# A change to a kernel

A Trainium2 kernel in raw Bass. Each change is traced through the code before it is run; then its result is given, and at the end why.

## The inputs

From the reference program:

~~~python
kernel_name = 'mk_gps_d1_gnn_r32_48c606'
~~~

The reference program's inputs, by name, type and shape:

~~~text
x: float32 [3125, 256]
src: int32 [50000]
dst: int32 [50000]
L0_gnn_W: float32 [256, 256]
L0_gnn_b: float32 [256]
L0_gnn_a_src: float32 [1, 8, 32]
L0_gnn_a_trg: float32 [1, 8, 32]
L0_mix_w_qkv: float32 [768, 256, 5]
L0_mix_bn_gamma: float32 [768]
L0_mix_bn_beta: float32 [768]
L0_mix_w_dw: float32 [768, 1, 5]
L0_mix_w_pw: float32 [768, 32, 1]
L0_mix_w_res: float32 [256, 512, 1]
L0_mix_b_res: float32 [256]
L0_ffn_Wr: float32 [256, 8]
L0_ffn_br: float32 [8]
L0_ffn_W1: float32 [8, 256, 256]
L0_ffn_b1: float32 [8, 256]
L0_ffn_g1: float32 [8, 256]
L0_ffn_be1: float32 [8, 256]
L0_ffn_m1: float32 [8, 256]
L0_ffn_v1: float32 [8, 256]
L0_ffn_W2: float32 [8, 256, 256]
L0_ffn_b2: float32 [8, 256]
L0_ffn_g2: float32 [8, 256]
L0_ffn_be2: float32 [8, 256]
L0_ffn_m2: float32 [8, 256]
L0_ffn_v2: float32 [8, 256]
L0_ffn_Wo: float32 [8, 256, 256]
L0_ffn_bo: float32 [8, 256]
~~~

## The kernel

This version passes the check below. Parts that the changes do not touch are left out, as marked.

~~~python
import itertools
import math
from contextlib import ExitStack
import numpy as np
import concourse.bass as bass
from concourse import mybir
F32 = mybir.dt.float32
F32R = mybir.dt.float32r
BF16 = mybir.dt.bfloat16
I32 = mybir.dt.int32
I16 = mybir.dt.int16
ALU = mybir.AluOpType
ACT = mybir.ActivationFunctionType
AX = mybir.AxisListType
P = 128
# ... lines 16 to 18 left out
KC = F // P
H = 8
DH = F // H
NT = -(-N // P)
LASTN = N - (NT - 1) * P
# ... lines 24 to 30 left out
OC = 512
NX = 8
# ... lines 33 to 49 left out
XT = 8
# ... lines 51 to 65 left out
BLOCKS = 7
BLOCK_TILES = [NT // BLOCKS + (i < NT % BLOCKS) for i in range(BLOCKS)]
FIRST_TILE = [sum(BLOCK_TILES[:b]) for b in range(BLOCKS)]
STEPS = [(e, i) for i in range(BLOCKS) for e in range(2)] + [(e, i) for e in range(2, NX) for i in range(BLOCKS)]
RAMP = 2 * BLOCKS
SHARE = RAMP + 1
FIRST_STEP = {e: STEPS.index((e, 0)) for e in range(NX)}
LAST_STEP = {e: STEPS.index((e, BLOCKS - 1)) for e in range(NX)}
SPLIT = {FIRST_STEP[e] - 2 + m: (e, m) for e in range(2, NX) for m in range(3)}
HALVES = [[(t, min(2, FIRST_TILE[b] + BLOCK_TILES[b] - t)) for t in range(FIRST_TILE[b], FIRST_TILE[b] + BLOCK_TILES[b], 2)]
          for b in range(BLOCKS)]
# ... lines 77 to 85 left out
PIECES = HALVES[0] + list(zip(FIRST_TILE[1:], BLOCK_TILES[1:]))
STRIP = 32
STRIPS = P // STRIP
TURNS = -(-NT // STRIPS)
MAXB = 512
def columns(b):
    left = N - FIRST_TILE[b] * P
    return min(BLOCK_TILES[b] * P, left + left % 2)
NARROW = len(STEPS) - 2
def pieces(n):
    tiles = list(range(BLOCK_TILES[STEPS[n][1]]))
# ... lines 97 to 100 left out
def cut(start, size):
    return slice(start, start + size) if isinstance(start, int) else bass.ds(start, size)
def need(eng, sem, count):
    if count > 0:
        eng.wait_ge(sem, count)
# ... lines 106 to 112 left out
def program(nc, a, out):
    with ExitStack() as ctx:
        def sb(name, shape, dt=F32):
            return ctx.enter_context(nc.sbuf_tensor(name, shape, dt))
        def sem(name):
            return ctx.enter_context(nc.semaphore(name))
        table = nc.dram_tensor("projected_rows", [NPAD, ROW], F32, kind="Internal").ap()
        dst16 = nc.dram_tensor("targets16", [NG * EG], I16, kind="Internal").ap()
        bank = [ctx.enter_context(nc.psum_tensor(f"bank{i}", [P, 512], F32)) for i in range(8)]
        b_q, b_k, b_v, b_o, b_z, b_hte = bank[:6]
        b_seg = bank[6:8]
        with ExitStack() as late:
            def late_sb(name, columns_, dt=F32R):
                return late.enter_context(nc.sbuf_tensor(name, [P, columns_], dt))
            late_sb("under_rows", KC * NPAD, F32)
            even = [late_sb(f"even{i}", KC * MAXB) for i in range(2)]
            late_sb("under_rows_8", 8 * ROW - 2 * KC * MAXB, F32)
# ... lines 130 to 137 left out
            hid_all = [late_sb(f"hid{i}", KC * MAXB, F32) for i in range(2)]
            hil_all = [late_sb(f"hil{i}", KC * MAXB) for i in range(4)]
            late_sb("under_x", 2 * KC * MAXB, F32)
            odd_ = [late_sb(f"odd{i}", KC * MAXB) for i in range(2)]
        FRH, FRL = (b[:, :].rearrange("p (k n) -> p k n", k=KC) for b in (frh_all, frl_all))
# ... lines 143 to 149 left out
        with ExitStack() as early_stack:
            def early_sb(name, columns_, dt=F32):
                return early_stack.enter_context(nc.sbuf_tensor(name, [P, columns_], dt))
# ... lines 153 to 159 left out
        ACC = sb("sums", [P, NT + 1, ROW])
# ... lines 161 to 167 left out
        junk = sb("junk", [P, OC])
# ... lines 169 to 174 left out
        ident = ip[:, 0, :]
# ... lines 176 to 222 left out
        wr = sb("wr", [P, KC, NX])
        wr2 = sb("wr2", [P, KC, 2 * NX], F32R)
        brb = sb("brb", [P, NX])
# ... lines 226 to 229 left out
        fvec = sb("fvec", [P, 10, KC * NX])
        ftmp = sb("ftmp", [P, 2, KC * NX])
        faff = sb("faff", [P, 4, KC * NX])
        gate = sb("gate", [P, NT, NX])
        winv = sb("winv", [P, NT, H])
        uflat = U[:, :, :, :].rearrange("p a m n -> p (a m n)")
        early = uflat.bitcast(I32)
        dst_rows = early[0:NG, 0:EG]
        dst_l = early[:, EG:EG + NG * EC].rearrange("p (g c) -> p g c", c=EC)
        mod_l = early[:, EG + NG * EC:EG + 2 * NG * EC].rearrange("p (g c) -> p g c", c=EC)
        row_i = early[:, 2432:2432 + P]
        rng_d = uflat[0:NG, 2560:2560 + 4 * NG]
        rng_f = uflat[0:NG, 2560 + 4 * NG:2564 + 4 * NG]
        prod = uflat[:, 0:KC * C2].rearrange("p (k n) -> p k n", k=KC)
        xst = [uflat[:, i * XS * F:(i + 1) * XS * F].rearrange("p (t f) -> p t f", f=F) for i in range(2)]
        d16 = ohT[1][:, :].bitcast(I16)[0:NG, 0:EG]
        ohf = [oh[i][:, :, :].rearrange("p c w -> p (c w)") for i in range(2)]
        wx = ohf[0][:, 0:KC * HW].rearrange("p (k n) -> p k n", k=KC)
        hbias = ohf[0][:, KC * HW:(KC + 1) * HW]
        wT = ohf[1][:, 0:KC * F].rearrange("p (c n) -> p c n", c=KC)
        bcolb = ohf[1][:, KC * F:KC * F + 256].rearrange("p (c m) -> p c m", c=KC)
        row_f = ohf[1][:, 1024:1024 + P]
        wpw = oT[:, 0:MC * 32].rearrange("p (c o) -> p c o", c=MC)
        S = ohf[1][:, 0:2 * XP].rearrange("p (k n) -> p k n", k=KC)
        kbuf = [U[:, i, 0, :] for i in range(2)]
        vbuf = [U[:, i, 1, :] for i in range(2)]
        qbuf = [U[:, i, 2, :] for i in range(2)]
# ... lines 257 to 262 stand in the diff
        s = {}
        for names_ in (
            "x_pad x_last xt_pad wa_in w_in b_in w_mix w_ffn edge_fill edges idn ablk_zero consts",
            "vchain achain gchain rsq_in rsq_out",
            "wt_ready wt_mm wa_ready wa_mm wx_ready hst_done rng_ready rng_mm dst_in d16_ready d16_out",
            "rows_in xs_ready sym_tr tr_done fs_ready proj_mm hp_ready tout",
            "cm_in cm_tr cm_red cm_mm exs_in exs_out k_mm shifted cov_mm s_copied",
            "sw_mm prod_ready var_mm baff_ready acc_init",
            "z_mm z_evac u_mm u_evac fsq_ready qk_ready eps_ready",
            "o_ready o_tr oT_ready r_mm mixed_ready no2_ready",
            "dstb_free win_tmp win_ready hte_ready z_part z_done zl_ready exp_done msg_ready",
# ... lines 274 to 280 stand in the diff
        x_part = [sem(f"x_part{i}") for i in range((NT - 1) // XT)]
        xt_part = [sem(f"xt_part{i}") for i in range(len(ROW_PARTS))]
        gath = [sem(f"gath{i}") for i in range(SLOTS)]
        dstl = [sem(f"dstl{i}") for i in range(2)]
        dstf = [sem(f"dstf{i}") for i in range(2)]
        x_back = [sem(f"x_back{i}") for i in range(2)]
        w_raw = [sem(f"w_raw{i}") for i in range(2)]
        def exps(par, chunks=EC):
            return b_seg[par][:, EXPS:EXPS + chunks * H].rearrange("p (c h) -> p c h", c=chunks)
        def rounds_of(t):
            if t == -1:
                return (0,), (1, 2)
            first_ = 3 * (t // 2 + 1)
            both = ((first_,), (first_ + 1,)) if t % 2 == 0 else ((first_ + 2,), ())
            return tuple(tuple(r for r in slot if r < ROUNDS) for slot in both)
        def round_of(r):
            pair, part = divmod(r, 3)
            start = 2 * pair * P
            return pair, range(2 * part, 2 * part + 2), start, min(2 * P, NPAD - start)
        def tiles_of(b):
            return range(FIRST_TILE[b], FIRST_TILE[b] + BLOCK_TILES[b])
        def output_of(n, i, j):
            size = min(P, columns(STEPS[n][1]) - j * P)
            home = bank[(7, 0, 1)[i] if n == len(STEPS) - 1 else 4 + i]
            y = home[0:size, 0:2 * F] if WIDE <= n < NARROW else home[0:size, (j % 2) * F:(j % 2 + 1) * F]
            return slice(j * P, j * P + size), y
        def store(eng, t, lo, hi, signal):
            eng.dma_start(out[t * P + lo:t * P + hi, :].rearrange("n (c f) -> n c f", c=KC), mixed[lo:hi, t]).then_inc(s[signal], 16)
        def turn_bank(t):
            return bank[6 + t % 2]
        def project_bank(t):
            return bank[t % AHEAD]
        block = ctx.enter_context(nc.Block())
        @block.sync
        def _(sp):
            sp.dma_start(wT, a["WT"].rearrange("(c p) i -> p c i", p=P)).then_inc(s["w_in"], 16)
            full = (NT - 1) * P
            for i, (lo, hi) in enumerate(ROW_PARTS):
                rows = a["x"][lo * P:(lo + XT) * P, :].rearrange("(t p) f -> p t f", p=P)
                sp.dma_start(x_in[:, lo:lo + XT, 0:F], rows).then_inc(x_part[i], 16)
# ... lines 321 to 323 left out
                cols_ = slice(lo * P, min(hi * P, N))
# ... lines 325 to 334 left out
            def targets(g):
                edges = CHUNKS[g] * P
                need(sp, s["dstb_free"], g - 1)
# ... lines 338 to 354 left out
            for dst, src in ((fvec[:, :, :], a["fvec"]), (wr[:, :, :], a["Wr"].rearrange("(k p) e -> p k e", p=P)),
                             (brb[:, :], a["br"][None, :].broadcast_to([P, NX]))):
                sp.dma_start(dst, src).then_inc(s["w_ffn"], 16)
            def weights(e):
                for m, w in enumerate(("W1", "W2", "Wo")):
                    src = a[w][e:e + 1].rearrange("e (k p) f -> p (e k) f", p=P)
                    sp.dma_start(raw[e % 2][:, m], src).then_inc(w_raw[e % 2], 16)
            def rows_back(b):
                first_ = FIRST_TILE[b]
                whole_ = min(BLOCK_TILES[b], NT - 1 - first_)
                src = a["x"][first_ * P:(first_ + whole_) * P, :].rearrange("(t p) f -> p t f", p=P)
                sp.dma_start(xst[b % 2][:, 0:whole_, :], src).then_inc(x_back[b % 2], 16)
                if whole_ < BLOCK_TILES[b]:
# ... lines 368 to 380 left out
            sp.wait_ge(s["bo_clear"], 1)
            for q in range(STRIPS):
                for part in range(3):
                    row = q * STRIP + part * NX
                    sp.dma_start(bo_raw[row:row + NX, :], a["bo"]).then_inc(s["bo_in"], 16)
            for b in range(2, BLOCKS):
                sp.wait_ge(s["rows_added"], b - 1)
                rows_back(b)
            for e in range(2, NX):
# ... lines 390 to 392 left out
            full = (NX - 1) * BLOCKS
            for b in range(BLOCKS - 1):
                sp.wait_ge(s["y_add"], PIECES_TO[full + b + 1])
                for t in tiles_of(b):
# ... lines 397 to 405 left out
        def _(pool):
# ... lines 407 to 412 left out
            chain.link(g.memset(ident[:, :], 0.0))
            g.affine_select(out=ident[:, :], in_=ident[:, :], compare_op=ALU.not_equal, fill=1.0, base=0,
# ... lines 415 to 422 left out
            def gather(grp):
                slot, t, paced, settled = grp % SLOTS, grp - LEAD - MIX0, grp >= SLOTS, grp >= 2 * SLOTS
                need(pool, s["g_free"], grp - SLOTS + 1)
                if paced:
                    need(pool, s["msg_ready"], grp - LEAD)
                elif grp == 3:
                    pool.wait_ge(s["cov_mm"], 1)
                for c in range(CHUNKS[grp]):
                    if settled and c == 5:
                        need(pool, s["hte_ready"], grp - LEAD + 2)
# ... lines 433 to 445 left out
            g.memset(bo_raw, 0.0).then_inc(s["bo_clear"], 1)
        @block.scalar
        def _(act):
# ... lines 449 to 457 left out
            for c in range(KC):
                for q in range(per_chunk):
                    h = c * per_chunk + q
                    rows = slice(q * DH, (q + 1) * DH)
                    ins = A.copy(ablk[rows, c, h:h + H + 1:H], acol[rows, c:c + 3:2])
            ins.then_inc(s["wa_ready"], 1)
            act.wait_ge(s["wt_mm"], 1)
            A.copy(wx[:, :, 0:F], b_hte[:, :].rearrange("p (k f) -> p k f", k=KC)).then_inc(s["wx_ready"], 1)
            act.wait_ge(s["wa_mm"], 1)
            A.copy(wx[:, :, F:HW], b_z[:, 0:KC * 2 * H].rearrange("p (k h) -> p k h", k=KC)).then_inc(s["wx_ready"], 1)
            A.copy(hbias[:, F:HW], b_z[:, 64:64 + 2 * H]).then_inc(s["wx_ready"], 1)
            def turned(t):
                act.wait_ge(s["tr_done"], t + 1)
                A.copy(FM[:, :, t * P:(t + 1) * P], turn_bank(t)[:, 0:F].rearrange("p (k n) -> p k n", k=KC)).then_inc(s["fs_ready"], 1)
            def targets_part(t):
                act.wait_ge(s["hp_ready"], t + 1)
                A.activation(hst[:, t, :], project_bank(t)[:, F:HW], ACT.Identity, scale=nd["rstd"][:, t:t + 1]).then_inc(s["hst_done"], 1)
            def inverse_root(y, v, count, tiles=slice(0, NT)):
# ... lines 476 to 480 left out
            inverse_root(nd["rstd"], nd["t1"], 1, slice(*ROW_PARTS[0]))
            for t in range(NT):
                targets_part(t)
                if t in STATS_AT:
                    inverse_root(nd["rstd"], nd["t1"], STATS_AT[t] + 1, slice(*ROW_PARTS[STATS_AT[t]]))
# ... lines 486 to 498 left out
            A.copy(S[:, 0, 0:F + 1], bank[0][:, 0:F + 1]).then_inc(s["s_copied"], 1)
            act.wait_ge(s["sym_tr"], 1)
            A.copy(S[:, 1, 0:F + 1], bank[1][:, 0:F + 1]).then_inc(s["s_copied"], 1)
# ... lines 502 to 509 left out
            def out_features(t):
                act.wait_ge(s["o_tr"], t + 1)
                A.copy(oT[:, :], b_o[:, :]).then_inc(s["oT_ready"], 1)
                A.activation(vbuf[t % 2], qbuf[t % 2], ACT.Square, accum_out=nd["no2"][:, t:t + 1]).then_inc(s["no2_ready"], 1)
            def squares(t):
                for m in range(3):
# ... lines 516 to 518 left out
                    need(act, s["u_evac"], 3 * t + m - 1)
                    A.activation(spill[(3 * t + m) % 2], bank[m][:, :], ACT.Square, accum_out=sq3[t % 2][:, m:m + 1]).then_inc(s["u_evac"], 1)
            def epsilon(t):
                e = epsr[t % 2]
                act.wait_ge(s["fsq_ready"], t + 1)
                need(act, s["no2_ready"], t - 1)
# ... lines 525 to 532 left out
            def batch_norm(r):
                pair, chunks, _, cols = round_of(r)
                act.wait_ge(s["z_mm"], r + 1)
                for i, c in enumerate(chunks):
# ... lines 537 to 539 left out
            def mixed_out(t):
                act.wait_ge(s["r_mm"], t + 1)
                A.copy(mixed[:, t], b_o[:, 0:F].rearrange("p (c n) -> p c n", c=KC)).then_inc(s["mixed_ready"], 1)
            def norms(t):
                act.wait_ge(s["ft_ready"], t + 1)
                need(act, s["nf2_ready"], t)
                A.activation(nspill[:, 0:F].rearrange("p (c n) -> p c n", c=KC), mixed[:, t], ACT.Square,
                             accum_out=nd["nf2"][:, t:t + 1]).then_inc(s["nf2_ready"], 1)
            def scaled(t):
                A.activation(mixed[:, t], mixed[:, t], ACT.Identity, scale=nd["ff"][:, t:t + 1]).then_inc(s["scaled"], 1)
            def split_weights(e, m):
# ... lines 551 to 557 left out
                A.copy(ew[:, e % 2, 0, m], raw[e % 2][:, m]).then_inc(s["w_hi"], 1)
# ... lines 559 to 567 left out
            for g in range(NG):
# ... lines 569 to 584 left out
                if g == NA + MIX0 + 1:
                    act.wait_ge(s["rsq_in"], 7)
                    scale_in(slice(0, NA))
# ... lines 588 to 590 left out
                if g == NT + MIX0:
                    act.wait_ge(s["rsq_in"], 8)
                    scale_in(slice(NA, NT))
                if g == NT + MIX0 + 1:
# ... lines 595 to 597 left out
                    A.copy(wrh[:, :, :], wr[:, :, :]).then_inc(s["wr_hi"], 1)
# ... lines 599 to 603 left out
                if g == NT + MIX0 + 2:
# ... lines 605 to 607 left out
                    act.wait_ge(s["ff_ready"], 1)
                    for tt in range(FIRST_TILE[2]):
                        scaled(tt)
                if g == NT + MIX0 + 3:
                    for tt in range(FIRST_TILE[2], NT):
                        scaled(tt)
                if g == NG - 2:
                    for e in range(2):
                        for m in range(3):
                            split_weights(e, m)
            def rstd(i):
                first_, n = PIECES[i]
                act.wait_ge(s["rstd_in"], i + 1)
                cols = slice(first_, first_ + n)
                chain.link(A.activation(nd["t2"][:, cols], nd["t1"][:, cols], ACT.Ln))
                A.activation(nd["rstd"][:, cols], nd["t2"][:, cols], ACT.Exp, scale=-0.5).then_inc(s["rstd_out"], 1)
            def norm2(i):
                first_, n = PIECES[i]
                act.wait_ge(s["xs2_in"], i + 1)
                for t in range(first_, first_ + n):
                    A.activation(ACC[:, t, 0:F].rearrange("p (c n) -> p c n", c=KC), mixed[:, t], ACT.Identity,
                                 bias=nd["nb"][:, t:t + 1], scale=nd["rstd"][:, t:t + 1]).then_inc(s["xs2_ready"], 1)
            def features2(t, n, half):
# ... lines 631 to 636 stand in the diff
                A.activation(gate[:, tiles, :], gate[:, tiles, :], ACT.Exp).then_inc(s["sm_out"], 1)
            def hidden(n, layer):
                (e, b), par = STEPS[n], n % 2
                cols = columns(b)
                mm, done, hi, lo = (s[f"h{layer + 1}_{x}"] for x in ("mm", "r", "hi", "lo"))
                for m in range(KC):
                    act.wait_ge(mm, n * KC + m + 1)
                    if m == 0:
                        need(act, lo, n)
                    j = e * KC + m
                    A.activation(hid[layer][:, m, 0:cols], bank[2 * layer + m][:, 0:cols], ACT.Relu, bias=faff[:, 2 * layer + 1, j:j + 1],
                                 scale=faff[:, 2 * layer, j:j + 1]).then_inc(done, 1)
                if layer == 0:
                    if n == 1 or n % 2 and 4 < n < RAMP - 1:
                        features_of((n + 1) // 2)
                    need(act, s["h2_mm"], (n - 1) * KC)
                else:
                    need(act, s["y_mm"], PIECES_TO[max(n - 1, 0)])
                act.wait_ge(done, n * KC + KC)
                A.copy(hidh[layer][par][:, :, 0:cols], hid[layer][:, :, 0:cols]).then_inc(hi, 1)
            def features_of(b):
                for half, (t, n) in enumerate(HALVES[b]):
                    features2(t, n, half)
            rstd(0)
            norm2(0)
            rstd(1)
            features2(*HALVES[0][0], 0)
# ... lines 664 to 669 stand in the diff
            for n in range(total):
                b, odd = divmod(n, 2)
                if not odd and 0 < b < BLOCKS - 1:
                    rstd(b + 2)
                    norm2(b + 2)
                if n == 2:
# ... lines 676 to 688 stand in the diff
                    A.copy(g3[:, :, 2 * NX:3 * NX].bitcast(F32R), gate[:, :, :])
                    act.wait_ge(s["bo_in"], 16 * 3 * STRIPS)
                    A.copy(bo_hi.bitcast(F32R), bo_raw).then_inc(s["g3_hi"], 1)
                if n == SHARE:
                    act.wait_ge(s["gt_tr"], 1)
                    A.copy(gT3[:, 0:4 * P], bank[6][:, 0:4 * P])
                    A.copy(gT3[:, 4 * P:6 * P], bank[7][:, 0:2 * P])
                    A.copy(gT3[0:STRIP, 6 * P:7 * P], bank[7][0:STRIP, 2 * P:3 * P]).then_inc(s["gt_ready"], 1)
            act.wait_ge(s["y_tile"], 2)
            store(act, NT - 2, 0, P, "out_act")
            act.wait_ge(s["y_tile"], 3)
            store(act, NT - 1, EVEN_ROWS, LASTN, "out_act")
        @block.tensor
        def _(pe):
            T = nc.tensor
            def keep_busy(count):
                for _ in range(count):
                    T.transpose(bank[7][:, 0:P], ident[:, :], ident[:, :])
            pe.wait_ge(s["idn"], 1)
            keep_busy(WARM)
            pe.wait_ge(s["wt_ready"], 1)
            for k in range(KC):
                for c in range(KC):
                    ins = T.transpose(b_hte[:, k * F + c * P:k * F + (c + 1) * P], wT[:, c, k * P:(k + 1) * P], ident[:, :])
# ... lines 713 to 720 left out
            def turn(t):
                pe.wait_ge(s["xs_ready"], t + 1)
                need(pe, s["fs_ready"], t - 1)
                for c in range(KC):
                    ins = T.transpose(turn_bank(t)[:, c * P:(c + 1) * P], x_in[:, t, c * P:(c + 1) * P], ident[:, :])
                ins.then_inc(s["tr_done"], 1)
            def project(t):
                for i, (lo, hi) in enumerate(ROW_PARTS):
# ... lines 729 to 732 left out
                need(pe, s["hst_done"], t - AHEAD + 1)
# ... lines 734 to 742 left out
            T.transpose(b_hte[0:2, 0:P], mx2[:, 0:2], ident[:, :]).then_inc(s["cm_tr"], 1)
# ... lines 744 to 755 left out
            def covariance(tiles):
                for t in tiles:
                    pe.wait_ge(s["shifted"], t + 1)
                    rows = P if t < NT - 1 else LASTN
                    for m in range(KC):
                        cols_ = slice(m * P, F + 1)
                        ins = T.matmul(bank[m][:, cols_], x_in[0:rows, t, m * P:(m + 1) * P], x_in[0:rows, t, cols_],
                                       start=(t == 0), stop=(t == NT - 1))
                return ins
            def spread():
                pe.wait_ge(s["w_mix"], 80)
                pe.wait_ge(s["s_copied"], 1)
                T.transpose(bank[1][:, 0:P], S[:, 0, P:F], ident[:, :]).then_inc(s["sym_tr"], 1)
                pe.wait_ge(s["s_copied"], 2)
                for m in range(KC):
                    for o, w in ((bank[2 + m][:, 0:512], slice(0, 512)), (bank[m][:, 0:256], slice(512, C2))):
# ... lines 772 to 791 left out
            def targets(g):
                pe.wait_ge(s["win_ready"], g + 1)
                need(pe, s["zl_ready"], g)
# ... lines 795 to 802 left out
            def largest_turned():
                pe.wait_ge(s["mx_tr"], 1)
                T.transpose(b_hte[0:1, 0:P], mx2[:, 0:1], ident[:, :]).then_inc(s["mx_mm"], 1)
# ... lines 806 to 825 left out
            def sums(g):
                pe.wait_ge(s["msg_ready"], g + 1)
                need(pe, s["acc_done"], g - 1)
                sums_of(g, {1: largest_turned, 5: guard_spread} if g == NG - 1 else {}).then_inc(s["seg_ready"], 1)
            def fill(count):
                pe.wait_ge(s["o_ready"], NT)
                pe.wait_ge(s["u_evac"], 3 * NT)
                for _ in range(count):
                    T.transpose(b_q[:, 0:P], ident[:, :], ident[:, :])
            def channels(r):
# ... lines 836 to 838 left out
                need(pe, s["z_evac"], r)
                for i, c in enumerate(chunks):
# ... lines 841 to 844 left out
            def u_rows(t):
                pe.wait_ge(s["z_evac"], 3 * (t // 2 + 1))
                need(pe, s["o_ready"], t)
                need(pe, s["u_evac"], 3 * t)
                for m in range(3):
                    for h in range(2):
                        c = 2 * m + h
                        ins = T.matmul(bank[m][:, h * 256:(h + 1) * 256], TT[t // 2 % 2][:, c, t % 2 * P:(t % 2 + 1) * P], ip[:, 0:c + 2:c + 1, :], start=True, stop=True)
                    ins.then_inc(s["u_mm"], 1)
            def out_features(t):
                pe.wait_ge(s["o_ready"], t + 1)
                need(pe, s["mixed_ready"], t)
                for c in range(4):
                    ins = T.transpose(b_o[:, c * P:(c + 1) * P], qbuf[t % 2][:, c * P:(c + 1) * P], ident[:, :])
# ... lines 859 to 879 left out
                t = g - MIX0
                if g == NG - 2:
                    fill(FILL[0])
                if g + 1 < NG:
                    targets(g + 1)
                if 0 <= t - 1 < NT:
                    out_features(t - 1)
                if 0 <= t < NT:
                    u_rows(t)
                early_rounds, late_rounds = rounds_of(t) if -1 <= t < NT else ((), ())
                for r in early_rounds:
                    channels(r)
                if g >= NG - 2:
                    fill(FILL[g - NG + 3])
                sums(g)
                more_sums(g - 1)
                if g + 1 < NG:
                    more_targets(g + 1)
                if 0 <= t - 1 < NT:
                    mixed_out(t - 1)
                for r in late_rounds:
                    channels(r)
            more_sums(NG - 1)
# ... lines 903 to 908 stand in the diff
                    fill(FILL[4])
                for j in range(n):
                    pe.wait_ge(s["xs2_ready"], t + j + 1)
                    for c in range(KC):
                        ins = T.transpose(bank[6 + half][:, j * F + c * P:j * F + (c + 1) * P], ACC[:, t + j, c * P:(c + 1) * P], ident[:, :])
                ins.then_inc(s["tr2_done"], n)
            def scores(b):
# ... lines 916 to 928 stand in the diff
                T.matmul(out_, lh, rl, start=False, stop=False)
                return T.matmul(out_, ll, rh, start=False, stop=(k == KC - 1))
            def weights(e, m):
                pe.wait_ge(s["w_hi"], 3 * e + m + 1)
                pe.wait_ge(s["w_lo"], 3 * e + m + 1)
            def first(n):
                e, b = STEPS[n]
                cols, par = columns(b), e % 2
                start = FIRST_TILE[b] * P
                if b == 0:
                    weights(e, 0)
                parts = [(t * P, (t + c) * P) for t, c in HALVES[0]] if n == 0 else [(0, cols)]
                need(pe, s["h1_r"], n * KC)
                for lo, hi in parts:
                    if e == 0:
                        pe.wait_ge(s["frl_ready"], -(-(start + hi) // P))
                    nodes_ = slice(start + lo, start + hi)
                    for m in range(KC):
                        w = slice(m * P, (m + 1) * P)
                        for k in range(KC):
                            ins = split_product(bank[m][:, lo:hi], ew[:, par, 0, 0, k, w], ew[:, par, 1, 0, k, w],
                                                FRH[:, k, nodes_], FRL[:, k, nodes_], k)
                        if hi == cols:
                            ins.then_inc(s["h1_mm"], 1)
            def second(n):
# ... lines 954 to 959 left out
                need(pe, s["h2_r"], n * KC)
                for m in range(KC):
                    if n == 0 and m == KC - 1:
                        turns_of(1)
                    w = slice(m * P, (m + 1) * P)
                    for k in range(KC):
                        ins = split_product(bank[2 + m][:, 0:cols], ew[:, e % 2, 0, 1, k, w], ew[:, e % 2, 1, 1, k, w],
                                            hidh[0][par][:, k, 0:cols], hidl[0][par][:, k, 0:cols], k)
                    ins.then_inc(s["h2_mm"], 1)
            def third(n):
# ... lines 970 to 974 left out
                if n == WIDE:
                    pe.wait_ge(s["x2b"], SHARE_SUMS[-1])
                for i, tiles in enumerate(pieces(n)):
# ... lines 978 to 994 left out
            def gates_turned():
                flat = g3_all[:, :]
                pe.wait_ge(s["g3_in"], 1)
                for i in range(TURNS):
                    rows = min(P, NT * STRIP - i * P)
                    ins = T.transpose(bank[6 + i // 4][0:rows, i % 4 * P:(i % 4 + 1) * P], flat[:, i * P:i * P + rows], ident[:, :])
                ins.then_inc(s["gt_tr"], 1)
            def shares(i):
                if i == 1:
                    pe.wait_ge(s["gt_ready"], 1)
                need(pe, s["x2b"], SHARE_SUMS[i - 1])
                for part, q in itertools.product(range(2), range(2)):
                    tiles = (QUADS[i - 1] + [[]])[q]
                    if part >= len(tiles):
                        continue
                    t = tiles[part]
                    row = t % STRIPS * STRIP
                    T.matmul(bank[6 + q][:, part * F:(part + 1) * F], gT3[row:row + STRIP, t // STRIPS * P:(t // STRIPS + 1) * P],
                             bo_split[row:row + STRIP, :], start=True, stop=True).then_inc(s["bo_mm"], 1)
            def turns_of(b):
                for half, (t, n) in enumerate(HALVES[b]):
                    turn2(t, n, half, b)
            turns_of(0)
            first(0)
            scores(0)
            total = NX * BLOCKS
            for n in range(total):
                b, odd = divmod(n, 2)
                if n + 1 < total:
# ... lines 1024 to 1030 stand in the diff
                    third(n - 1)
                if n == SHARE:
                    gates_turned()
                if SHARE < n <= SHARE + len(QUADS):
                    shares(n - SHARE)
            third(total - 1)
        @block.vector
        def _(dve):
            V = nc.vector
            link = Chain(dve, s["vchain"]).link
            def newton(y, v, tmp):
                link(V.tensor_tensor(tmp, y, y, ALU.mult))
                link(V.tensor_tensor(tmp, tmp, v, ALU.mult))
                link(V.tensor_scalar(tmp, tmp, -0.5, 1.5, ALU.mult, ALU.add))
                link(V.tensor_tensor(y, y, tmp, ALU.mult))
            def mean_and_variance(tiles):
                mean, var, d, st = mv[:, tiles, 0], mv[:, tiles, 1], nd["t2"][:, tiles], stats[:, tiles, :]
                V.tensor_tensor(d, st[:, :, 1], st[:, :, 4], ALU.subtract)
                V.tensor_tensor(mean, st[:, :, 1], st[:, :, 4], ALU.add)
                link(V.tensor_tensor(var, st[:, :, 2], st[:, :, 5], ALU.add))
                V.tensor_tensor(d, d, d, ALU.mult)
                V.tensor_scalar(mean, mean, 0.5, None, ALU.mult)
                link(V.tensor_scalar(var, var, 1.0 / F, None, ALU.mult))
                link(V.scalar_tensor_tensor(out=var, in0=d, scalar=0.25, in1=var, op0=ALU.mult, op1=ALU.add))
# ... lines 1055 to 1066 left out
            link(V.tensor_scalar(low_i[:, :], col_i[:, :], 3 * NX, None, ALU.bitwise_and))
            link(V.tensor_scalar(low[:, :], low_i[:, :], 2 * NX, None, ALU.is_equal))
# ... lines 1069 to 1072 left out
            def part_stats(i):
# ... lines 1074 to 1080 left out
                mean_and_variance(slice(lo, hi))
                V.tensor_scalar(nd["t1"][:, lo:hi], mv[:, lo:hi, 1], LN_EPS, None, ALU.add).then_inc(s["rsq_in"], 1)
            def part_roots(i):
                tiles = slice(*ROW_PARTS[i])
                dve.wait_ge(s["rsq_out"], i + 1)
                newton(nd["rstd"][:, tiles], nd["t1"][:, tiles], nd["t0"][:, tiles])
            var = mv[:, :, 1]
            def row_norms():
                link(V.tensor_tensor(nd["t0"], nd["rstd"], nd["rstd"], ALU.mult))
# ... lines 1090 to 1109 left out
            def row_scales():
# ... lines 1111 to 1116 left out
                link(V.tensor_tensor(nd["scale"], nd["rstd"], f0, ALU.mult))
                V.scalar_tensor_tensor(out=nd["nb"], in0=mv[:, :, 0], scalar=-1.0, in1=nd["scale"], op0=ALU.mult, op1=ALU.mult).then_inc(s["rows_in"], 1)
            def project(t):
                dve.wait_ge(s["proj_mm"], t + 1)
                V.scalar_tensor_tensor(out=ACC[:, t, :], in0=project_bank(t)[:, 0:ROW], scalar=nd["rstd"][:, t:t + 1],
# ... lines 1122 to 1125 left out
            def smallest():
# ... lines 1127 to 1132 left out
                V.tensor_tensor(rng_d.rearrange("p (c g) -> p c g", c=4), ident[0:NG, 0:NG][:, None, :].broadcast_to([NG, 4, NG]),
# ... lines 1134 to 1204 left out
            def window(g):
# ... lines 1206 to 1208 left out
                need(dve, s["win_ready"], g)
# ... lines 1210 to 1259 left out
            def largest_weights(g):
                par = g % 2
                weights_ = exps(par) if g < NG - 1 else G[g % SLOTS][:, :, F:ROW]
                parts = [(P, slice(0, EC))] if CHUNKS[g] == EC else [(P, slice(0, REST)), (PART, slice(REST, REST + 1))]
                for rows, cs in parts:
                    ins = V.tensor_tensor(mxe[0:rows, cs, :], mxe[0:rows, cs, :], weights_[0:rows, cs, :], ALU.max)
# ... lines 1266 to 1272 left out
            def accumulate(g, tile):
                for part, mask in ((tile, above), (tile + 1, below)):
                    rows = ACC[:, bass.ds(part, 1), :].rearrange("p a f -> p (a f)")
                    ins = V.scalar_tensor_tensor(out=rows, in0=b_seg[g % 2][:, 0:ROW], scalar=mask[:, g:g + 1], in1=rows, op0=ALU.mult, op1=ALU.add)
# ... lines 1277 to 1281 left out
            def collect(g):
                ch, par = CHUNKS[g], g % 2
                tile, more = tile_of.pop(g), more_of.pop(g)
                need(dve, s["acc_done"], g)
# ... lines 1286 to 1322 left out
            for m in range(KC):
                V.tensor_tensor(prod[:, m, 0:512], wqkv[:, m, 0:512], bank[2 + m][:, 0:512], ALU.mult)
                ins = V.tensor_tensor(prod[:, m, 512:C2], wqkv[:, m, 512:C2], bank[m][:, 0:C2 - 512], ALU.mult)
            ins.then_inc(s["prod_ready"], 1)
            for q in range(P // 32):
                rows = slice(q * 32, (q + 1) * 32)
                V.tensor_tensor(ip[rows, 1:MC + 1, q * 32:(q + 1) * 32], wpw[rows],
                                mixvec[rows, 2, :][:, :, None].broadcast_to([32, MC, 32]), ALU.mult)
# ... lines 1331 to 1377 left out
            def add_rows(b):
                n = BLOCK_TILES[b]
                partial = FIRST_TILE[b] + n == NT
                m = mixed[:, FIRST_TILE[b]:FIRST_TILE[b] + n]
                dve.wait_ge(s["scaled"], FIRST_TILE[b] + n)
                dve.wait_ge(x_back[b % 2], 16 * (b // 2 + 1 + partial))
                V.tensor_tensor(m, m, xst[b % 2][:, 0:n, :].rearrange("p t (c n) -> p t c n", c=KC), ALU.add).then_inc(s["rows_added"], 1)
# ... lines 1385 to 1395 left out
            for g in range(1, NG):
                t = g - MIX0
                if g == NT + MIX0 + 1:
                    scale_in(slice(NA, NT))
# ... lines 1400 to 1427 left out
                if g == NA + MIX0 + 1:
                    scale_in(slice(0, NA))
                if g == NA + MIX0 + 2:
                    dve.wait_ge(s["rsq_out"], 7)
                    scale_out(slice(0, NA))
# ... lines 1433 to 1435 left out
                if g == NT + MIX0 + 1:
# ... lines 1437 to 1441 left out
                    scale_out(slice(NA, NT))
# ... lines 1443 to 1452 left out
                    V.tensor_tensor(wrl[:, :, :], wr[:, :, :], wrh[:, :, :].bitcast(F32), ALU.subtract).then_inc(s["wr_lo"], 1)
                if g == NT + MIX0 + 2:
# ... lines 1455 to 1459 left out
                    V.tensor_tensor(nd["ff"], nd["ff"], nd["t1"], ALU.mult).then_inc(s["ff_ready"], 1)
# ... lines 1461 to 1474 left out
            weights_of(slice(0, BLOCK_TILES[0]))
# ... lines 1476 to 1478 left out
            def weigh_rows(i):
                first_, n = PIECES[i]
                ts = slice(first_, first_ + n)
# ... lines 1482 to 1485 left out
            def residual(i):
                first_, n = PIECES[i]
                ts = slice(first_, first_ + n)
                m = mixed[:, ts]
                dve.wait_ge(s["rows_added"], max(i - 1, 0) + 1)
                link(V.tensor_tensor(m, m, ACC[:, ts, 0:F].rearrange("p t (c n) -> p t c n", c=KC), ALU.add))
            def statistics(i):
                first_, n = PIECES[i]
                cols = slice(first_, first_ + n)
# ... lines 1495 to 1501 left out
            def rstd(i):
                first_, n = PIECES[i]
                cols = slice(first_, first_ + n)
                dve.wait_ge(s["rstd_out"], i + 1)
                newton(nd["rstd"][:, cols], nd["t1"][:, cols], nd["t2"][:, cols])
                V.scalar_tensor_tensor(out=nd["nb"][:, cols], in0=mv[:, cols, 0], scalar=-1.0, in1=nd["rstd"][:, cols],
                                       op0=ALU.mult, op1=ALU.mult).then_inc(s["xs2_in"], 1)
            def rest_rows(t, n, half):
                dve.wait_ge(s["frh_ready"], t + n)
                rows = slice(t * P, (t + n) * P)
                V.tensor_tensor(FRL[:, :, rows].rearrange("p k (t n) -> p k t n", n=P), bank[6 + half][:, 0:n * F].rearrange("p (t k n) -> p k t n", k=KC, n=P),
                                FRH[:, :, rows].bitcast(F32).rearrange("p k (t n) -> p k t n", n=P), ALU.subtract).then_inc(s["frl_ready"], n)
            def softmax_in(b):
                n = BLOCK_TILES[b]
                g_ = gate[:, FIRST_TILE[b]:FIRST_TILE[b] + n, :]
                dve.wait_ge(s["lg_mm"], b + 1)
                link(V.tensor_reduce(g_, bank[7][:, 0:n * 2 * NX].rearrange("p (t h e) -> p t e h", h=2, e=NX), AX.X, ALU.add))
                link(V.tensor_tensor(g_, g_, brb[:, None, :].broadcast_to([P, n, NX]), ALU.add))
                link(V.tensor_reduce(gred[:, 0:n], g_, AX.X, ALU.max))
                V.tensor_tensor(g_, g_, gred[:, 0:n, None].broadcast_to([P, n, NX]), ALU.subtract).then_inc(s["sm_in"], 1)
            def softmax_out(b):
                n = BLOCK_TILES[b]
                g_ = gate[:, FIRST_TILE[b]:FIRST_TILE[b] + n, :]
                dve.wait_ge(s["sm_out"], b + 1)
                link(V.tensor_reduce(gred[:, 0:n], g_, AX.X, ALU.add))
                link(V.reciprocal(gred[:, 0:n], gred[:, 0:n]))
                link(V.tensor_tensor(g_, g_, gred[:, 0:n, None].broadcast_to([P, n, NX]), ALU.mult))
                V.sem_inc(s["gates"], 1)
            def rest_of(n, layer):
                cols, par = columns(STEPS[n][1]), n % 2
                dve.wait_ge(s[f"h{layer + 1}_hi"], n + 1)
                V.tensor_tensor(hidl[layer][par][:, :, 0:cols], hid[layer][:, :, 0:cols], hidh[layer][par][:, :, 0:cols].bitcast(F32),
                                ALU.subtract).then_inc(s[f"h{layer + 1}_lo"], 1)
            def add_outputs(n):
                e, b = STEPS[n]
                need(dve, s["y_add"], PIECES_TO[n])
                for i, tiles in enumerate(pieces(n)):
                    dve.wait_ge(s["y_mm"], PIECES_TO[n] + i + 1)
                    for j in tiles:
                        nodes_, y = output_of(n, i, j)
                        t = FIRST_TILE[b] + j
                        rows = nodes_.stop - nodes_.start
                        m = mixed[0:rows, t]
                        if n < WIDE or n >= NARROW:
                            ins = V.scalar_tensor_tensor(out=m, in0=y.rearrange("p (c n) -> p c n", c=KC), scalar=gate[0:rows, t, e:e + 1],
# ... lines 1547 to 1549 left out
                        link(V.scalar_tensor_tensor(out=m, in0=high, scalar=gate[0:rows, t, e:e + 1], in1=m, op0=ALU.mult, op1=ALU.add))
                        ins = V.scalar_tensor_tensor(out=m, in0=low_, scalar=gate[0:rows, t, e:e + 1], in1=m, op0=ALU.mult, op1=ALU.add)
                    ins.then_inc(s["y_tile"] if n == len(STEPS) - 1 else s["y_add"], 1)
            def split_gates():
                dve.wait_ge(s["g3_hi"], 1)
                V.memset(g3[:, :, 3 * NX:STRIP], 0.0)
                V.tensor_tensor(g3[:, :, NX:2 * NX], gate[:, :, :], g3[:, :, 0:NX], ALU.subtract)
                link(V.tensor_scalar(bo_hi, bo_hi, keep[:, 0:1], None, ALU.mult))
                V.scalar_tensor_tensor(out=bo_split, in0=bo_raw, scalar=low[:, 0:1], in1=bo_hi, op0=ALU.mult, op1=ALU.add).then_inc(s["g3_in"], 1)
            def add_shares(i):
                quad = QUADS[i - 1]
                dve.wait_ge(s["y_add"], PIECES_TO[SHARE + i])
                dve.wait_ge(s["bo_mm"], SHARE_TILES[i])
                for q, tiles in enumerate(quad):
                    m = mixed[:, tiles[0]:tiles[-1] + 1:STRIPS]
                    V.tensor_tensor(m, m, bank[6 + q][:, 0:len(tiles) * F].rearrange("p (t c n) -> p t c n", c=KC, n=P), ALU.add).then_inc(s["x2b"], 1)
                dve.wait_ge(s["x2b"], SHARE_SUMS[i])
            def rest_rows_of(b):
                for half, (t, n) in enumerate(HALVES[b]):
                    rest_rows(t, n, half)
            node_rows(0)
            statistics(0)
            weigh_rows(1)
            rstd(0)
            residual(1)
            statistics(1)
            split_weights(0, 2)
            rstd(1)
            rest_rows(*HALVES[0][0], 0)
            weights_of(slice(BLOCK_TILES[0], NT))
            rest_rows(*HALVES[0][1], 1)
            split_weights(1, 0)
            node_rows(2)
            statistics(2)
            rest_of(0, 0)
            rstd(2)
            softmax_in(0)
            rest_rows_of(1)
# ... lines 1588 to 1595 stand in the diff
                    rest_of(n + 1, 0)
                if n == 0:
                    softmax_out(0)
                if odd and b + 2 < BLOCKS:
                    statistics(b + 3)
                if n < 2:
                    split_weights(1, n + 1)
# ... lines 1603 to 1612 stand in the diff
                    add_rows(b + 2)
                    node_rows(b + 3)
                if n == SHARE - 1:
                    split_gates()
                if SHARE < n <= SHARE + len(QUADS):
                    add_shares(n - SHARE)
            add_outputs(total - 1)
def _layout(i):
    def g(name):
        return np.asarray(i[name])
    def cols(v):
        return v.reshape(NX, KC, P).transpose(2, 0, 1).reshape(P, NX * KC)
    def chunked(v):
        return v.reshape((2, 4, 3, 32) + v.shape[1:]).swapaxes(1, 2).swapaxes(0, 1)
    def per_partition(v):
        return chunked(v).reshape(MC, P).T
    whole = (NG - 1) * EG
    tail = {k + "_t": g(k)[whole:whole + LASTE // P * P].reshape(LASTE // P, P).T for k in ("src", "dst")}
    arrays = {
        **tail,
        "x": g("x"), "src": g("src"), "dst": g("dst"),
        "src_l": g("src")[:whole].reshape(NG - 1, EC, P).transpose(2, 0, 1),
        "dst_l": g("dst")[:whole].reshape(NG - 1, EC, P).transpose(2, 0, 1),
# ... lines 1636 to 1657 left out
~~~

## The check

Each version is built for the chip and then run in the instruction-level simulator with its race detector on. The run must end, and the outputs must be finite and agree with the reference within bounds. A version can fail by a data race, a semaphore race, a deadlock, NaN or inf, wrong values, a read of memory that it has not written, or a refusal by the build. The simulator fills memory that was never written with NaN and refuses most reads of bytes that still belong to an earlier tile.

## Change 1, to the kernel above

~~~diff
--- before.py
+++ after.py
@@ -257,6 +257,7 @@
         nspill = exr[:, :, :].rearrange("p t h -> p (t h)").bitcast(BF16)
         spill = [junk[:, :].bitcast(BF16)[:, i * 512:(i + 1) * 512] for i in range(2)]
         wrh, wrl = wr2[:, :, 0:NX], wr2[:, :, NX:2 * NX]
+        lgt = junk[0:2 * NX, 0:MAXB]
         bo_raw, bo_hi = wres[:, 0, :], wres[:, 1, :]
         names = ("rstd f0 inv_f0 n2 n t0 t1 t2 fsq no2 rs nf2 ff scale nb").split()
         nd = {k: nodes[:, i, :] for i, k in enumerate(names)}
@@ -274,7 +275,7 @@
             "seg_ready acc_done g_free xoT xhte xoh xseg",
             "ft_ready nf2_ready th_in th_out m_ready faff_in faff_out wr_hi wr_lo",
             "mx_tr mx_red mx_mm winv_ready weighed rstd_in rstd_out xs2_in xs2_ready tr2_done",
-            "frh_ready frl_ready lg_mm sm_in sm_out gates g3_hi g3_in gt_tr gt_ready bo_clear bo_in bo_mm x2b ff_ready scaled rows_added",
+            "frh_ready frl_ready lgt_mm lgt_in lg_mm sm_in sm_out gates g3_hi g3_in gt_tr gt_ready bo_clear bo_in bo_mm x2b ff_ready scaled rows_added",
             "w_hi w_lo h1_mm h1_r h1_hi h1_lo h2_mm h2_r h2_hi h2_lo y_mm y_add y_tile out_done out_act",
         ):
             s.update({k: sem(k) for k in names_.split()})
@@ -631,6 +632,10 @@
                 act.wait_ge(s["tr2_done"], t + n)
                 A.copy(FRH[:, :, t * P:(t + n) * P].rearrange("p k (t n) -> p k t n", n=P),
                        bank[6 + half][:, 0:n * F].rearrange("p (t k n) -> p k t n", k=KC, n=P)).then_inc(s["frh_ready"], n)
+            def scores_copied(b):
+                act.wait_ge(s["lgt_mm"], b + 1)
+                need(act, s["lg_mm"], b)
+                A.copy(lgt[:, 0:BLOCK_TILES[b] * P], bank[6][0:2 * NX, 0:BLOCK_TILES[b] * P]).then_inc(s["lgt_in"], 1)
             def softmax(b):
                 act.wait_ge(s["sm_in"], b + 1)
                 tiles = slice(FIRST_TILE[b], FIRST_TILE[b] + BLOCK_TILES[b])
@@ -664,6 +669,7 @@
             norm2(1)
             features2(*HALVES[0][1], 1)
             hidden(0, 0)
+            scores_copied(0)
             rstd(2)
             norm2(2)
             total = NX * BLOCKS
@@ -676,13 +682,15 @@
                     features_of(2)
                 if n + 1 < total:
                     hidden(n + 1, 0)
+                if odd and b + 1 < BLOCKS:
+                    scores_copied(b + 1)
                 if n in SPLIT:
                     split_weights(*SPLIT[n])
                 if n == 0:
                     softmax(0)
+                hidden(n, 1)
                 if odd and b + 1 < BLOCKS:
                     softmax(b + 1)
-                hidden(n, 1)
                 if n == SHARE - 2:
                     act.wait_ge(s["gates"], BLOCKS)
                     A.copy(g3[:, :, 0:NX].bitcast(F32R), gate[:, :, :])
@@ -903,6 +911,7 @@
             fill(FILL[3])
             def turn2(t, n, half, b):
                 need(pe, s["frl_ready"], FIRST_TILE[b])
+                need(pe, s["lgt_in"], b)
                 if half == 1:
                     need(pe, s["sm_in"], b)
                 if t == HALVES[0][1][0]:
@@ -916,13 +925,17 @@
                 pe.wait_ge(s["frl_ready"], FIRST_TILE[b] + BLOCK_TILES[b])
                 if b == 0:
                     pe.wait_ge(s["wr_lo"], 1)
-                for j, t in enumerate(tiles_of(b)):
-                    rows = slice(t * P, (t + 1) * P)
-                    o = bank[7][:, j * 2 * NX:(j + 1) * 2 * NX]
-                    for k in range(KC):
-                        T.matmul(o, FRH[:, k, rows], wr2[:, k, :], start=(k == 0), stop=False)
-                    for k in range(KC):
-                        ins = T.matmul(o[:, 0:NX], FRL[:, k, rows], wrh[:, k, :], start=False, stop=(k == KC - 1))
+                rows = slice(FIRST_TILE[b] * P, (FIRST_TILE[b] + BLOCK_TILES[b]) * P)
+                o = bank[6][0:2 * NX, 0:BLOCK_TILES[b] * P]
+                for k in range(KC):
+                    T.matmul(o, wr2[:, k, :], FRH[:, k, rows], start=(k == 0), stop=False)
+                for k in range(KC):
+                    ins = T.matmul(o[0:NX, :], wrh[:, k, :], FRL[:, k, rows], start=False, stop=(k == KC - 1))
+                ins.then_inc(s["lgt_mm"], 1)
+            def scores_turned(b):
+                pe.wait_ge(s["lgt_in"], b + 1)
+                for j in range(BLOCK_TILES[b]):
+                    ins = T.transpose(bank[7][:, j * 2 * NX:(j + 1) * 2 * NX], lgt[:, j * P:(j + 1) * P], ident[0:2 * NX, 0:2 * NX])
                 ins.then_inc(s["lg_mm"], 1)
             def split_product(out_, lh, ll, rh, rl, k):
                 T.matmul(out_, lh, rh, start=(k == 0), stop=False)
@@ -1024,7 +1037,11 @@
                     first(n + 1)
                 if odd and b + 1 < BLOCKS:
                     scores(b + 1)
+                if n == 0:
+                    scores_turned(0)
                 second(n)
+                if odd and b + 1 < BLOCKS:
+                    scores_turned(b + 1)
                 if not odd and 0 < b < BLOCKS - 1:
                     turns_of(b + 1)
                 if n >= 1:
@@ -1588,8 +1605,6 @@
             total = NX * BLOCKS
             for n in range(total):
                 b, odd = divmod(n, 2)
-                if odd and b + 1 < BLOCKS:
-                    softmax_in(b + 1)
                 if not odd and 0 < b < BLOCKS - 1:
                     rest_rows_of(b + 1)
                 if n + 1 < total:
@@ -1603,10 +1618,12 @@
                 if n in SPLIT:
                     split_weights(*SPLIT[n])
                 if odd and b + 1 < BLOCKS:
-                    softmax_out(b + 1)
+                    softmax_in(b + 1)
                 if odd and b + 2 < BLOCKS:
                     rstd(b + 3)
                 rest_of(n, 1)
+                if odd and b + 1 < BLOCKS:
+                    softmax_out(b + 1)
                 if n >= 1:
                     add_outputs(n - 1)
                 if not odd and b + 2 < BLOCKS:
~~~

### Trace

1. The hunks in order.
   - `lgt = junk[0:2 * NX, 0:MAXB]` gives 16 partitions by 512 fp32 of `junk`.
   - Semaphores `lgt_mm` and `lgt_in` are added.
   - ACT gains `scores_copied(b)`: `bank[6]` rows 0:16 to `lgt`.
   - ACT calls it after `hidden(0, 0)` and at odd n; `softmax(b + 1)` moves behind `hidden(n, 1)`.
   - `turn2` gains `need(pe, s["lgt_in"], b)`.
   - `scores` writes transposed logits to `bank[6]`; `scores_turned` transposes `lgt` into `bank[7]` and increments `lg_mm`.
   - PE calls `scores_turned(0)` before `second(0)`, and `scores_turned(b + 1)` after `second(n)` at odd n.
   - DVE moves `softmax_in(b + 1)` to the old place of `softmax_out`, which moves behind `rest_of(n, 1)`.

2. Shapes. `MAXB = 512`, so a block has at most four tiles. `wr2[:, k, :]` is K=128, M=16; `FRH[:, k, rows]` streams at most 512 columns; the output is 16 partitions by at most 2 KiB, one bank. The correction has M=8 and lands on partitions 0:8. Each transpose takes [16, 128] fp32 with a [16, 16] identity and gives [128, 16]. All operands are legal for PE, and ACT may read PSUM.

3. Accumulation bits. The k=0 matmul has `start=True` over partitions 0:16 and all columns used. The Trainium skill's PSUM page says bits are held per quadrant and column on trn2, so the `start=False` correction to rows 0:8 adds. The matmul with `stop=True` does not write rows 8:16; the page says `last_mm` has no observable effect on hardware. The three products equal the old ones: columns 0:NX get FRH·wrh + FRL·wrh and the others FRH·wrl.

4. Layout for the softmax. Transpose j fills `bank[7][:, j*16:(j+1)*16]` with e at 0:8 and the low half at 8:16, matching `"p (t h e) -> p t e h"`. Same values, summed over h.

5. Can `bank[6]` be overwritten early? `scores(b)` waits for `frl_ready` over the block. That increment comes from `rest_rows`, which itself waited on `frh_ready`, so both readers of the turned rows are done. The next writer, `turn2` of block b+1, has `need(pe, s["lgt_in"], b + 1)`, met only when `scores_copied(b)` has read the bank. Closed.

6. `bank[7]`. For b=0, `scores_turned(0)` follows `scores(0)`, whose wait covers both halves. `turns_of(1)` is inside `second(0)`, later, and its half 1 needs `sm_in` 1. For b=1, n=1: `scores(1)`, `second(1)`, `scores_turned(1)`; `turns_of(2)` comes at n=2 and needs `sm_in` 2. The `sm_in` increment is on the last op of `softmax_in`, after the linked read of the bank. Closed.

7. `lgt` reuse. `scores_copied(b)` has `need(act, s["lg_mm"], b)`, so the transposes of b-1 are complete. Each transpose waits for `lgt_in` b+1. Earlier `spill` writes in `junk` reach `u_evac` 3*NT, which PE awaits in `fill` before the turns that ACT later waits on. All bytes read, 0:BLOCK_TILES[b]*P on 16 partitions, were written by that copy.

8. Does some other buffer share the bytes of `junk`? The `late` buffers lie deliberately over later allocations; `under_x` is 2048 words, exactly the two `xst` parts of `U`, and `odd_` takes the next 2048. `U` has three 512-word parts for two parities as named, so `odd_[1]` reaches beyond 3072 words into whatever follows `U`. If that were `junk`, the write of `odd_[1]` at odd n would land on it. The order of allocation around `junk` is left out, so this is an open risk, not a finding.

9. Startup deadlock? ACT runs `hidden(0, 0)`, then waits for `lgt_mm` 1. PE reaches `scores(0)` after `first(0)`; DVE supplies `frl_ready` through both `rest_rows` calls without needing ACT's `rstd(2)`. Then PE `first(1)` needs `h1_r` KC, already given, and `scores_turned(0)` gets `lgt_in` 1. DVE does `rest_of(0, 0)`, `rstd(2)`, `softmax_in(0)`; ACT's `rstd(2)` follows the copy. `turns_of(1)` gets `sm_in` 1, and `features_of(1)` in `hidden(1, 0)` gets its turns. No cycle.

10. Loop n=1. ACT `hidden(2, 0)` needs `first(2)` and `h1_lo` 2, given at DVE n=0; then `scores_copied(1)` needs `lgt_mm` 2 and `lg_mm` 1. PE `second(1)` needs `h2_r` KC from `hidden(0, 1)`, then `scores_turned(1)`. DVE `softmax_in(1)` gets `lg_mm` 2, then `rstd(3)` waits for ACT's `rstd(3)` at n=2. Between them ACT has `hidden(1, 1)`, needing `h2_lo` 1 from DVE n=0, and `softmax(1)`, needing `sm_in` 2, which DVE gave before blocking. `rest_of(1, 1)` and `softmax_out(1)` then find `h2_hi` 2 and `sm_out` 2. The order turns without a cycle.

11. Middle and last. At n=4, `turns_of(3)` needs `lgt_in` 3 and `sm_in` 3, both from n=3. The last is n=11: `scores(6)`, `scores_turned(6)`, `softmax_out(6)`. ACT waits for `gates` 7 at n=13, before `gates_turned` at 15 reuses banks 6 and 7. `add_outputs(n - 1)` for block 1 starts at n=3, after `softmax_out(1)` at n=1.

12. Moved DVE neighbours. `gred` is written by `softmax_in` and read by its final subtraction; `softmax_out` rewrites it only after `sm_out`, which follows `sm_in`. `rstd` and `rest_of` between them name `nd`, `mv` and `hid*`, not `gate` or `gred`. Closed.

13. Weighing. Banks, counts and order all close on printed lines. The riskiest new access is ACT's write of `lgt`, closed against PE by `need(act, s["lg_mm"], b)`; only the unseen placement of `junk` under `odd_` remains. The forecast is a pass.

Verdict before the run: it passes the check (chance of passing: 66 in 100).

### Result

The version passed the check. It also gave the right result on a Trainium2 chip.

## Why change 1 passed

A near version deadlocked:

~~~text
DeadlockException: Deadlock detected!
simulate(): machine quiescent with 32 timeline(s) still parked — deadlock:
  core 0 I-17375: parked on SemWait { wait: SyncWait { sync_type: semaphore, id: 196, ant_name: Some("rstd_out"), wait_mode: sem_ge_imm, wait_value: Some(4), wait_reg: None }, receive_overhead_ns: 7 }
  core 0 I-18560: parked on SemWait { wait: SyncWait { sync_type: semaphore, id: 96, ant_name: Some("barrier_Pool_Activation_PE_DVE_SP_gather"), wait_mode: sem_ge_imm, wait_value: Some(4), wait_reg: None }, receive_overhead_ns: 8 }
[cut]
~~~

From that version to this one:

~~~diff
--- before.py
+++ after.py
@@ -1618,8 +1618,8 @@
                 if n in SPLIT:
                     split_weights(*SPLIT[n])
+                if odd and b + 1 < BLOCKS:
+                    softmax_in(b + 1)
                 if odd and b + 2 < BLOCKS:
                     rstd(b + 3)
-                if odd and b + 1 < BLOCKS:
-                    softmax_in(b + 1)
                 rest_of(n, 1)
                 if odd and b + 1 < BLOCKS:
~~~

The easiest place to break is DVE's odd pass, where `softmax_in(b + 1)` now shares a spot with `rstd(b + 3)`. The code decides: each queue runs in order, so DVE must give `sm_in` before it blocks on something ACT produces only after `softmax(b + 1)`.

At n=1, DVE's `rstd(3)` waits for `rstd_out` 4. ACT produces that in its own `rstd(3)` at n=2, behind `softmax(1)`, which waits for `sm_in` 2. Here `softmax_in(b + 1)` stands ahead of `rstd(b + 3)`. It needs only `lg_mm` 2, which follows `second(1)`, `lgt_in` 2 and `scores_copied(1)`, none of which needs DVE's `rstd(3)`.

The near version swaps the two. DVE stops in `rstd(3)`, `sm_in` stays at 1, and ACT stops in `softmax(1)`. The message shows I-17375 parked on `rstd_out` with wait value 4, which matches `i + 1` for i=3. It is likely DVE's wait. ACT's wait on `sm_in` is not among the printed lines. In the kernel before the change, `softmax_in(b + 1)` at the top of the pass kept the same order.

The trace in hindsight. The forecast was right. Step 10 decided it: it placed DVE's `sm_in` 2 before the block on ACT's `rstd(3)` at n=2, the exact order that the near version reverses. Step 8 rested on left-out lines: the size `XS`, the place of `junk`, and which hidden buffers `odd_` serves are not printed. The passing race check leaves no reported fault from that overlap in the simulated run. Step 13 named the `lgt` write as the riskiest access, while the near version's deadlock lay in the DVE order that step 10 closed.

To carry over. When a producer call is moved within one engine's in-order loop, list the blocking waits now ahead of it, and check at the first trip that the other engine can meet each without first needing that producer's increment.
